# A change to a kernel

A Trainium2 kernel in raw Bass. Each change is traced through the code before it is run; then its result is given, and at the end why.

## The inputs

From the reference program:

~~~python
kernel_name = 'mk_recurrent_d2_jaxref_r8_0a98ec'
~~~

The reference program's inputs, by name, type and shape:

~~~text
L0_attn_x: float32 [4, 512, 256]
L0_attn_wq: float32 [256, 2048]
L0_attn_wk: float32 [256, 512]
L0_attn_wv: float32 [256, 64]
L0_attn_wo: float32 [256, 256]
L0_ffn_w_gate_up: float32 [2048, 256]
L0_ffn_w_proj: float32 [256, 1024]
L1_attn_Wq: float32 [256, 256]
L1_attn_bq: float32 [256]
L1_attn_Wk: float32 [256, 256]
L1_attn_bk: float32 [256]
L1_attn_Wv: float32 [256, 256]
L1_attn_bv: float32 [256]
L1_attn_Wo: float32 [256, 256]
L1_attn_bo: float32 [256]
L1_ffn_W0: float32 [1024, 256]
L1_ffn_bias0: float32 [1024]
L1_ffn_W1: float32 [256, 1024]
L1_ffn_bias1: float32 [256]
~~~

## The kernel

This version passes the check below. Parts that the changes do not touch are left out, as marked.

~~~python
import numpy as np
import concourse.bass as bass
from concourse import mybir
from contextlib import ExitStack
F32 = mybir.dt.float32
F32R = mybir.dt.float32r
BF16 = mybir.dt.bfloat16
F16 = mybir.dt.float16
ALU = mybir.AluOpType
ACT = mybir.ActivationFunctionType
AX = mybir.AxisListType
P = 128
B, SEQ, DIM = 4, 512, 256
TT = SEQ // P
DC = DIM // P
EPS = 1e-5
NH, NKV, DQK, DV = 16, 4, 128, 16
REP = NH // NKV
WIN, FRONT = 64, 32
SCALE0 = 1.0 / float(np.sqrt(np.float32(DQK)))
WKEYS = WIN + P
UNIT_W = WKEYS + FRONT
MASKED = -1e30
SLOT = 32
DVE1 = DV + 1
HID = 1024
HC = HID // P
# ... lines 28 to 30 left out
GH = 4
NG = NH // GH
SCALE1 = 1.0 / float(np.sqrt(HD))
DATA_ROWS = 3 * SLOT + HD
MROW = DATA_ROWS
RSQRT = 13
S16 = SEQ // 32
class Signal:
    def __init__(self, sem, per):
        self.sem, self.per = sem, per
# ... lines 41 to 48 stand in the diff
    jobs += [("xt", 1, c) for c in range(DC)]
    jobs += [("qk", 0), ("qk", 1), ("v1", 0), ("v1", 1)]
    jobs += [("dup", i) for i in range(4)] + [("qk", 2), ("qk", 3)]
    jobs += [("dup", i) for i in range(4, HC)] + [("mt", 0)]
    for g in range(NG):
        jobs += ([("mt", g + 1)] if g + 1 < NG else []) + [("down", g)]
# ... lines 55 to 67 stand in the diff
        def sb(name, shape, dt=F32):
            return ctx.enter_context(nc.sbuf_tensor(name, shape, dt))
        def sem(name):
            return ctx.enter_context(nc.semaphore(name))
        def sig(name, per):
            return Signal(sem(name), per)
        wrope = sb("wrope", [P, 5, DC, DQK])
        wv_sb = sb("wv_sb", [P, DC, NKV * DV])
        wo0_sb = sb("wo0_sb", [P, NKV, DIM])
        wguT = sb("wguT", [P, DC, 2 * HID], F32R)
        wpT = sb("wpT", [P, HC, DIM])
        w1q_sb = sb("w1q_sb", [P, DC, DIM])
        w1k_sb = sb("w1k_sb", [P, DC, DIM])
        w1v_sb = sb("w1v_sb", [P, DC, DIM])
        wo1_sb = sb("wo1_sb", [P, 2, DIM])
        w0T = sb("w0T", [P, 3, DC, HID], BF16)
        w1T = sb("w1T", [P, 3, HC, DIM], BF16)
        bqk_sb = sb("bqk_sb", [P, 4])
        b0_sb = sb("b0_sb", [P, HC])
# ... lines 87 to 89 left out
        cos_sb = sb("cos_sb", [P, SEQ])
        sin_sb = sb("sin_sb", [P, SEQ])
        mask_first = sb("mask_first", [P, P])
        mask_rest = sb("mask_rest", [P, UNIT_W])
        ident = sb("ident", [P, P])
        identb = sb("identb", [P, P], BF16)
        ones1 = sb("ones1", [P, 1])
        X = sb("X", [P, 2, TT, DIM])
# ... lines 98 to 104 left out
        H = sb("H", [P, HC, SEQ])
        th = sb("th", [P, 2, SEQ])
# ... lines 107 to 122 left out
        def cut(at, *dims):
            n = int(np.prod(dims))
            names = "abcd"[:len(dims)]
            v = region[:, at:at + n]
            if len(dims) == 1:
                return v
            return v.rearrange(f"p ({' '.join(names)}) -> p {' '.join(names)}",
                               **{c: d for c, d in zip(names, dims)})
# ... lines 131 to 140 left out
        P1 = cut(0, 8, SEQ)
        Tn = cut(4096, 2, HD, GH * (S16 // 2))
        Y = cut(5120, 2, SEQ)
        x16 = cut(6144, SEQ).bitcast(F16).rearrange("p (c n) -> p c n", c=DC)
        TE1 = cut(11008, TT, DIM)
        e16 = F.bitcast(F16)
        stage = cut(7680, 2, 2, SEQ).bitcast(F32R)
        WCOL = 2 * HID * DIM // P + DIM * HID // P
# ... lines 149 to 164 stand in the diff
        jobs = misc_jobs()
        at = {name: n for n, name in enumerate(jobs)}
        misc_full = sig("misc_full", len(jobs))
# ... lines 168 to 173 left out
        wrope_loaded = [sig(f"wrope_loaded{k}", 16 * NKV) for k in range(5)]
        NDEAL = 8
        spilled = sig("spilled", 32)
# ... lines 177 to 182 stand in the diff
        fraw_loaded = sem("fraw_loaded")
        kr_ones = sem("kr_ones")
        const_set = sem("const_set")
# ... lines 186 to 189 left out
        xhi_ready = sig("xhi_ready", DC)
# ... lines 191 to 226 left out
        wt_full, wt_freed = sem("wt_full"), sem("wt_freed")
        tern_act = sem("tern_act")
        tern_scaled = sem("tern_scaled")
        tern_marked = sem("tern_marked")
        tern_step = [sem("tern_dve"), sem("tern_pool")]
# ... lines 232 to 238 stand in the diff
                "xt": lambda: [(xnT_ready, DC + n + 1) if name[1] else (xlo_ready, n + 1)],
                "v0": lambda: [(v0_ready, 2)],
                "rope": lambda: [(swap_done, 2 * n + 2)],
                "gate": lambda: [(gate_done, n + 1)],
                "up": lambda: [(h_ready, n + 1)],
                "proj": lambda: [(f_ready, n + 1)],
                "wo0": lambda: [(sg_step, n + 1)],
# ... lines 246 to 254 left out
        def misc_take(pe, b, name):
            n = at[name] - 3
            for signal, count in released(jobs[n]):
                if n >= 0:
                    pe.wait_ge(signal.sem, signal.at(b, count))
                elif b > 0:
                    pe.wait_ge(signal.sem, signal.at(b - 1, count))
        def misc_done(ins, name):
            ins.then_inc(misc_full.sem, 1)
        def misc_wait(eng, b, name):
            eng.wait_ge(misc_full.sem, misc_full.at(b, at[name] + 1))
# ... lines 266 to 272 stand in the diff
            return ap.unsqueeze(2).broadcast_to([P, PG, GS])
        block = ctx.enter_context(nc.Block())
        @block.sync
# ... lines 276 to 282 stand in the diff
                    .then_inc(x_loaded[b % 2].sem, 16)
            def load_wrope(b, r):
                if r >= 5:
                    sp.wait_ge(cos_done.sem, cos_done.at(b, r - 4))
                elif b:
                    sp.wait_ge(cos_done.sem, cos_done.at(b - 1, 5 * NKV + r - 4))
                sp.dma_start(wrope[:, r % 5], A["wrope"][r].rearrange("(c p) n -> p c n", p=P))\
                    .then_inc(wrope_loaded[r % 5].sem, 16)
            def spill(b, j):
                sp.wait_ge(hi_ready.sem, hi_ready.at(b, 2 * j + 2))
                sp.wait_ge(lo_ready.sem, lo_ready.at(b, 2 * j + 2))
                sp.dma_start(scratch[j], stage.bitcast(F32)).then_inc(spilled.sem, 16)
            def deal(b, g):
                sp.wait_ge(spilled.sem, spilled.at(b, 16 * (g // 2 + 1)))
                if g >= 2 or b:
                    sp.wait_ge(o_full.sem, o_full.at(b, NKV + g - 1 if g >= 2 else 0))
# ... lines 299 to 305 left out
            def max_rows(b, g):
                sp.wait_ge(mrhi_ready.sem, mrhi_ready.at(b, g + 1))
                sp.wait_ge(mrlo_ready.sem, mrlo_ready.at(b, g + 1))
                for part in range(2):
                    row = MROW + part
                    sp.dma_start(Qr[row:row + 1, g % 2, :, :].bitcast(F32)
                                 .rearrange("o h (t c) -> o (h t) c", c=P), mr[:, part, :].bitcast(F32)).then_inc(m_loaded[g % 2].sem, 16)
            def store(b, t):
# ... lines 314 to 324 stand in the diff
                sp.dma_start(tern_raw[i].rearrange("p (r d) -> p r d", d=src.shape[2]), src)\
# ... lines 326 to 354 stand in the diff
                        load_wrope(b + 1, r)
                spill(b, 0)
                deal(b, 0)
# ... lines 358 to 366 left out
            for k in range(2):
                sp.wait_ge(out_stored[k].sem, out_stored[k].at(B // 2, 0))
        @block.gpsimd
# ... lines 370 to 378 stand in the diff
                g, i = r // 5, r % 5
                dst = kT[:, g % 2, :] if i == 0 else qT[:, g % 2, i - 1, :]
                pool.wait_ge(swap_done.sem, swap_done.at(b, 2 * (r + 1)))
                nc.gpsimd.tensor_tensor(sw[:, r % 2, :], sw[:, r % 2, :], sin_sb[:, :], ALU.mult)\
# ... lines 383 to 385 left out
                nc.gpsimd.tensor_tensor(dst, dst, sw[:, r % 2, :], ALU.add)\
                    .then_inc(rope_done.sem, 1)
            def squares(b, i):
                pool.wait_ge(h_ready.sem, h_ready.at(b, i + 1))
                if i == 0:
                    nc.gpsimd.tensor_tensor(sq[:, 1, :], H[:, 0, :], H[:, 0, :], ALU.mult)\
                        .then_inc(sq_step.sem, 1)
                    return
                pool.wait_ge(sq_step.sem, sq_step.at(b, 2 * i - 1))
                nc.gpsimd.tensor_tensor(sq[:, 0, :], H[:, i, :], H[:, i, :], ALU.mult)\
                    .then_inc(sq_step.sem, 1)
# ... lines 397 to 450 stand in the diff
                    j = n - 8
# ... lines 452 to 463 stand in the diff
                    misc_wait(act, b, name)
                    nc.scalar.activation(xnT[:, c, :], misc(name)[:, :], ACT.Copy)\
                        .then_inc(xnT_ready.sem, 1)
                    if layer == 0:
                        nc.scalar.activation(xnT_hi[:, c, :], misc(name)[:, :], ACT.Copy)\
                            .then_inc(xhi_ready.sem, 1)
            def swap(b, r):
                act.wait_ge(cos_done.sem, cos_done.at(b, r + 1))
                if b or r >= 2:
                    act.wait_ge(rope_done.sem, rope_done.at(b, max(r - 1, 0)))
                src = misc(("rope", r))
                nc.scalar.activation(sw[0:64, r % 2, :], src[64:128, :], ACT.Copy)\
                    .then_inc(swap_done.sem, 1)
                nc.scalar.activation(sw[64:128, r % 2, :], src[0:64, :], ACT.Copy)\
                    .then_inc(swap_done.sem, 1)
# ... lines 479 to 491 left out
            def half_tanh(b, i):
                misc_wait(act, b, ("gate", i))
                if b or i >= 2:
                    act.wait_ge(h_ready.sem, h_ready.at(b, max(i - 1, 0)))
                nc.scalar.activation(th[:, i % 2, :], misc(("gate", i))[:, :], ACT.Tanh, scale=0.5)\
                    .then_inc(th_ready.sem, 1)
            def high_part(b, j):
# ... lines 499 to 502 left out
                dst = stage[:, j % 2, 0, :]
                if j % 2 == 0:
                    src = src.rearrange("p (q s) -> p q s", s=S16)
                    dst = dst.rearrange("p (s q) -> p q s", s=S16)
                nc.scalar.activation(dst, src, ACT.Identity, bias=bqk_sb[:, j:j + 1])\
# ... lines 508 to 535 stand in the diff
                        .then_inc(te_ready.sem, 1)
                xnT_copies(b, 1)
                high_part(b, 0)
                high_part(b, 1)
                for i in range(HC):
# ... lines 541 to 544 left out
                    nc.scalar.activation(H16[:, i, 0:SEQ], misc(("dup", i))[:, :], ACT.Gelu,
                                         bias=b0_sb[:, i:i + 1]).then_inc(gelu_done.sem, 1)
# ... lines 547 to 551 left out
                for g in range(NG):
                    for i in range(4 * GH):
                        n = 4 * GH * g + i
                        act.wait_ge(t_full.sem, t_full.at(b, L0T + n + 1))
                        nc.scalar.activation(P1[:, n % 8, :], t_bank[n % 2][:, :], ACT.Exp, scale=SCALE1)\
# ... lines 557 to 559 left out
                    act.wait_ge(e_ready.sem, e_ready.at(b, g + 1))
                    nc.scalar.activation(TE1[:, g, :], e16[:, g, 0:DIM], ACT.Tanh, scale=0.5)\
# ... lines 562 to 588 stand in the diff
                    name = ("xt", layer, c)
                    misc_take(pe, b, name)
                    for t in range(TT):
                        mm = nc.tensor.transpose(misc(name)[:, t * P:(t + 1) * P],
                                                 xn[:, t, c * P:(c + 1) * P], ident[:, :])
                    misc_done(mm, name)
                pe.wait_ge(xnT_ready.sem, xnT_ready.at(b, (layer + 1) * DC))
            def product(b, name, lhs, width=SEQ):
                misc_take(pe, b, name)
                for c in range(DC):
                    mm = nc.tensor.matmul(misc(name)[:, 0:width], lhs(c), xnT[:, c, :],
                                          start=(c == 0), stop=(c == DC - 1))
                misc_done(mm, name)
            def rope_job(b, r):
                g, i = r // 5, r % 5
                pe.wait_ge(wrope_loaded[i].sem, wrope_loaded[i].at(b, 16 * (g + 1)))
                product(b, ("rope", r), lambda c: wrope[:, i, c, :])
            def values0(b):
                name = ("v0",)
                misc_take(pe, b, name)
                w = NKV * DV
                places = [(0, P, 0, 0)]
                for t in range(1, TT):
                    places += [(t, P, 0, t * P - WIN), (TT - 1 + t, WIN, 0, t * P + WIN),
                               (TT - 1 + t, FRONT, WIN, 0)]
                for tile, m, at, tok in places:
                    for c in range(DC):
                        mm = nc.tensor.matmul(misc(name)[at:at + m, tile * w:(tile + 1) * w],
                                              xnT[:, c, tok:tok + m], wv_sb[:, c, :],
                                              start=(c == 0), stop=(c == DC - 1))
                misc_done(mm, name)
            def scores0(b, u):
                g, t = u // TT, u % TT
                for h in range(REP):
# ... lines 623 to 629 left out
                    dst = s_bank[h // 2][:, (h % 2) * 256:(h % 2) * 256 + UNIT_W]
                    q = qT[:, g % 2, h, t * P:(t + 1) * P]
                    if t == 0:
                        mm = nc.tensor.matmul(dst[:, 0:P], q, kT[:, g % 2, 0:P], start=True, stop=True)
# ... lines 634 to 638 left out
                    if h % 2 == 1:
                        mm.then_inc(s_full.sem, 1)
            def turn_probs0(b, u):
# ... lines 642 to 647 left out
                for h in range(REP):
                    mm = nc.tensor.transpose(t_bank[0][:, h * P:(h + 1) * P], Sm[:, u % 2, h, 0:P],
                                             ident[:, :])
                mm.then_inc(t_full.sem, 1)
                if t:
# ... lines 653 to 656 left out
                    for h in range(REP):
                        mm = nc.tensor.transpose(t_bank[1][0:UNIT_W - P, h * P:(h + 1) * P],
                                                 Sm[:, u % 2, h, P:UNIT_W], ident[:, :])
                    mm.then_inc(t_full.sem, 1)
            def attend0(b, u):
# ... lines 662 to 671 left out
                for tile, m, k in blocks:
                    for h in range(REP):
                        mm = nc.tensor.matmul(o_bank[h * SLOT:h * SLOT + DVE1, t * P:(t + 1) * P],
                                              V0[0:m, tile, g, :], PT[0:m, u % 2, k, h * P:(h + 1) * P],
                                              start=(k == 0), stop=(k == len(blocks) - 1))
                if t == TT - 1:
                    mm.then_inc(o_full.sem, 1)
            def token_rows(b, name, lhs, rhs, n, first=None):
                misc_take(pe, b, name)
                if first:
                    first()
                for c in range(n):
                    mm = nc.tensor.matmul(misc(name)[:, 0:DIM], lhs(c), rhs(c),
                                          start=(c == 0), stop=(c == n - 1))
# ... lines 686 to 692 stand in the diff
                    for n, (part, c) in enumerate((part, c) for part in (xnT_hi, xnT_lo) for c in range(DC)):
# ... lines 694 to 714 stand in the diff
                        turn_probs0(b, s - 1)
                    if s >= 2:
# ... lines 717 to 722 left out
                pe.wait_ge(h_ready.sem, h_ready.at(b, HC))
                for t in range(TT):
                    rows = slice(t * P, (t + 1) * P)
                    name = ("proj", t)
                    token_rows(b, name, lambda c: H[:, c, rows], lambda c: wpT[:, c, :], HC,
                               first=sums_of_squares if t == 0 else None)
                pe.wait_ge(ot_ready.sem, ot_ready.at(b, NKV))
                for t in range(TT):
                    rows = slice(t * P, (t + 1) * P)
# ... lines 732 to 739 stand in the diff
                    w = (w1q_sb, w1k_sb)[j % 2]
                    product(b, ("qk", j), lambda c: w[:, c, (j // 2) * P:(j // 2 + 1) * P])
                qk_job(0)
                qk_job(1)
                for j in range(2):
                    misc_take(pe, b, ("v1", j))
                    for t in range(2):
                        tok = (2 * j + t) * P
                        for c in range(DC):
                            mm = nc.tensor.matmul(misc(("v1", j))[:, t * DIM:(t + 1) * DIM],
# ... lines 750 to 752 left out
                pe.wait_ge(x16_ready.sem, x16_ready.at(b, DC))
                def up1_job(i):
                    name = ("dup", i)
                    misc_take(pe, b, name)
                    for n, (k, c) in enumerate((k, c) for k in range(3) for c in range(DC)):
                        mm = nc.tensor.matmul(misc(name)[:, :], w0T[:, k, c, i * P:(i + 1) * P],
# ... lines 759 to 790 left out
                def attend1(g, i):
# ... lines 792 to 796 left out
                    mm = nc.tensor.matmul(o_bank[h * SLOT:h * SLOT + DVE1, :], V1[:, k, GH * g + h, :],
                                          P1[:, n % 8, :], start=(k == 0), stop=(k == TT - 1))
                    if i == 4 * GH - 1:
                        mm.then_inc(o_full.sem, 1)
# ... lines 801 to 807 left out
                for g in range(NG):
# ... lines 809 to 822 left out
                    pe.wait_ge(gelu_done.sem, gelu_done.at(b, HC))
# ... lines 824 to 826 left out
                for t in range(TT):
                    rows = slice(t * P, (t + 1) * P)
                    token_rows(b, ("wo1", t), lambda c: Y[:, c, rows], lambda c: wo1_sb[:, c, :], 2)
        @block.vector
        def _(dve):
            nc.vector.memset(ones_rows, 1.0).then_inc(const_set, 1)
            nc.vector.memset(ones1[:, :], 1.0).then_inc(const_set, 1)
            nc.vector.memset(V0[:, :, :, DV:DVE1], 1.0).then_inc(const_set, 1)
# ... lines 835 to 841 stand in the diff
                        lambda: nc.vector.tensor_scalar(tscl[i], tsum[i], 1.0 / GS, None, ALU.mult),
                        lambda: nc.vector.tensor_scalar(tscl[i], tscl[i], 1e-8, None, ALU.max),
                        lambda: nc.vector.tensor_scalar(tthr[i], tscl[i], 257.0 / 512.0, None, ALU.mult))):
                    link().then_inc(tern_scaled, 1)
                    dve.wait_ge(tern_scaled, 4 * n + k + 1)
            def quantise(i):
                w, a, s = tern_w[0], tern_a[0], tern_s[0]
                q = tern_q[:, i * PIECE:(i + 1) * PIECE]
                for n, (out_, in0, in1, op) in enumerate((
                        (grouped(a), grouped(a), spread(tthr[i]), ALU.is_gt),
                        (a, a, s, ALU.mult),
# ... lines 853 to 876 stand in the diff
                chain = [
                    lambda: nc.vector.tensor_scalar(v, src, scale, eps, ALU.mult, ALU.add),
# ... lines 879 to 888 left out
                for n, link in enumerate(chain):
                    link().then_inc(signal.sem, 1)
                    dve.wait_ge(signal.sem, signal.at(b, base + n + 1))
            def layernorm(b, layer):
                k, base = b % 2, layer * (2 * TT + RSQRT)
                if layer == 0:
                    dve.wait_ge(x_loaded[k].sem, x_loaded[k].at(b // 2, 16))
                for t in range(TT):
                    if layer == 1:
                        dve.wait_ge(x1_ready.sem, x1_ready.at(b, t + 1))
                    nc.vector.bn_stats(stats[:, t, :], X[:, k, t, :]).then_inc(ln_step.sem, 1)
                dve.wait_ge(ln_step.sem, ln_step.at(b, base + TT))
                for t in range(TT):
                    nc.vector.bn_aggr(meanvar[:, t, :], stats[:, t, :]).then_inc(ln_step.sem, 1)
                dve.wait_ge(ln_step.sem, ln_step.at(b, base + 2 * TT))
                rsqrt(meanvar[:, :, 1], 1.0, EPS, ln_step, b, base + 2 * TT)
                if b or layer:
                    dve.wait_ge(xnT_ready.sem, xnT_ready.at(b, layer * DC))
# ... lines 907 to 910 left out
            def low_rows(b):
                for c in range(DC):
                    misc_wait(dve, b, ("xt", 0, c))
                    dve.wait_ge(xhi_ready.sem, xhi_ready.at(b, c + 1))
                    nc.vector.tensor_tensor(xnT_lo[:, c, :], misc(("xt", 0, c))[:, :], xnT_hi[:, c, :],
                                            ALU.subtract).then_inc(xlo_ready.sem, 1)
            def values0(b):
                misc_wait(dve, b, ("v0",))
                src = misc(("v0",))[:, 0:(2 * TT - 1) * NKV * DV]\
                    .rearrange("p (t g d) -> p t g d", g=NKV, d=DV)
                nc.vector.tensor_copy(V0[:, 0:TT, :, 0:DV], src[:, 0:TT]).then_inc(v0_ready.sem, 1)
                m = UNIT_W - P
                nc.vector.tensor_copy(V0[0:m, TT:, :, 0:DV], src[0:m, TT:]).then_inc(v0_ready.sem, 1)
            def times_cos(b, r):
                g, i = r // 5, r % 5
                dst = kT[:, g % 2, :] if i == 0 else qT[:, g % 2, i - 1, :]
                misc_wait(dve, b, ("rope", r))
                nc.vector.tensor_tensor(dst, misc(("rope", r))[:, :], cos_sb[:, :], ALU.mult)\
                    .then_inc(cos_done.sem, 1)
# ... lines 930 to 941 left out
            def first_blocks(b, u):
                dve.wait_ge(t_full.sem, t_full.at(b, t_index(u, 0) + 1))
                nc.vector.tensor_copy(PT[:, u % 2, 0, :], t_bank[0][:, :]).then_inc(pt1_ready.sem, 1)
            def gate(b, i):
                misc_wait(dve, b, ("gate", i))
                dve.wait_ge(th_ready.sem, th_ready.at(b, i + 1))
                nc.vector.scalar_tensor_tensor(out=th[:, i % 2, :], in0=th[:, i % 2, :], scalar=1.0,
                                               in1=misc(("gate", i))[:, :], op0=ALU.add, op1=ALU.mult)\
                    .then_inc(gate_done.sem, 1)
            def times_up(b, i):
                misc_wait(dve, b, ("up", i))
                dve.wait_ge(gate_done.sem, gate_done.at(b, i + 1))
                nc.vector.tensor_tensor(H[:, i, :], misc(("up", i))[:, :], th[:, i % 2, :], ALU.mult)\
                    .then_inc(h_ready.sem, 1)
# ... lines 956 to 969 left out
            def outputs1(b, g):
                v = turn_outputs(b, NKV + g)[:, :, 0:HD].rearrange("p (k s) d -> p k s d", k=2)
                dst = Tn[:, :, :, g * 8:(g + 1) * 8].rearrange("p k d s -> p k s d")
                r = rden[:, :].rearrange("p (k s) -> p k s", k=2).unsqueeze(3)\
                    .broadcast_to([P, 2, S16 // 2, HD])
                nc.vector.tensor_tensor(dst, v, r, ALU.mult).then_inc(o_step.sem, 1)
# ... lines 976 to 980 left out
            def add_residual(b, t, sg_count, done):
                dve.wait_ge(sg_step.sem, sg_step.at(b, sg_count))
                x = X[:, b % 2, t, :]
                nc.vector.scalar_tensor_tensor(out=x, in0=F[:, t, :], scalar=0.5, in1=x,
                                               op0=ALU.mult, op1=ALU.add).then_inc(done.sem, 1)
# ... lines 986 to 1003 stand in the diff
                        for r in rope_at(s):
                            times_cos(b, r)
# ... lines 1006 to 1012 stand in the diff
                    src = misc(("proj", t))
                    misc_wait(dve, b, ("proj", t))
                    if t == 0:
                        rsqrt(src[:, DIM:DIM + TT], 1.0 / HID, 4 * EPS_RMS, fr_step, b, 0)
# ... lines 1017 to 1020 left out
                for t in range(TT):
                    misc_wait(dve, b, ("wo0", t))
                    dve.wait_ge(g_ready.sem, g_ready.at(b, t + 1))
                    nc.vector.tensor_tensor(F[:, t, :], misc(("wo0", t))[:, 0:DIM], TE0[:, t, :], ALU.mult)\
# ... lines 1025 to 1027 left out
                for c in range(DC):
                    dve.wait_ge(xnT_ready.sem, xnT_ready.at(b, DC + c + 1))
# ... lines 1030 to 1057 left out
                def negate_max(g):
                    dve.wait_ge(mx1_done.sem, mx1_done.at(b, 4 * GH * (g + 1)))
# ... lines 1060 to 1063 left out
                    nc.vector.tensor_tensor(mr[:, 1, :], misc(("mt", g))[0:4 * GH, 0:P], mr[:, 0, :],
                                            ALU.subtract).then_inc(mrlo_ready.sem, 1)
# ... lines 1066 to 1086 left out
                for t in range(TT):
                    misc_wait(dve, b, ("wo1", t))
                    nc.vector.tensor_tensor(F[:, t, :], misc(("wo1", t))[:, 0:DIM], bo_bc[:, :], ALU.add)\
# ... lines 1090 to 1099 left out
    first = ((j <= i) & (j > i - WIN)) | ((j < FRONT) & (j <= i - WIN))
# ... lines 1101 to 1119 left out
    wo0 = np.zeros((NKV, REP, SLOT, DIM), np.float32)
    wo0[:, :, :DV] = np.asarray(L0_attn_wo).reshape(NKV, REP, DV, DIM)
    wo1 = np.asarray(L1_attn_Wo).reshape(2, S16 // 2, NG, GH, DIM).transpose(0, 3, 2, 1, 4)
# ... lines 1123 to 1134 left out
    arrays, A = {}, {}
# ... lines 1136 to 1138 left out
        A[name] = nc.dram_tensor("in_" + name, a.shape, mybir.dt.from_np(a.dtype), kind="ExternalInput").ap()
# ... lines 1140 to 1143 left out
~~~

## The check

Each version is built for the chip and then run in the instruction-level simulator with its race detector on. The run must end, and the outputs must be finite and agree with the reference within bounds. A version can fail by a data race, a semaphore race, a deadlock, NaN or inf, wrong values, a read of memory that it has not written, or a refusal by the build. The simulator fills memory that was never written with NaN and refuses most reads of bytes that still belong to an earlier tile.

## Change 1, to the kernel above

~~~diff
--- before.py
+++ after.py
@@ -41,8 +41,7 @@
     def at(self, b, count):
         return b * self.per + count
 def misc_jobs():
-    jobs = [("xt", 0, c) for c in range(DC)] + [("v0",)]
-    jobs += [("rope", 0), ("rope", 1), ("gate", 0), ("rope", 2), ("up", 0), ("rope", 3), ("rope", 4)]
+    jobs = [("xt", 0, c) for c in range(DC)] + [("rope", r) for r in range(5)] + [("v0",)]
     for s in range(NKV * TT):
         jobs += [("rope", r) for r in rope_at(s)] + ffn_at(s)
     jobs += [("proj", t) for t in range(TT)] + [("wo0", t) for t in range(TT)]
@@ -55,13 +54,15 @@
     jobs += [("wo1", t) for t in range(TT)]
     assert len(jobs) % 3 == 0
     return jobs
+FFN_PER_UNIT = [0, 0, 0, 2, 0, 1, 1, 2, 0, 1, 1, 2, 2, 2, 2, 0]
 def ffn_at(s):
-    return [("gate" if s % 2 == 0 else "up", s // 2 + 1)] if s // 2 + 1 < HC else []
+    n = sum(FFN_PER_UNIT[:s])
+    return [(("gate", "up")[k % 2], k // 2) for k in range(n, n + FFN_PER_UNIT[s])]
 def rope_at(s):
     g, t = s // TT, s % TT
     if g + 1 >= NKV:
         return []
-    return ([5 * (g + 1)] if t == 0 else []) + [5 * (g + 1) + 1 + t]
+    return [5 * (g + 1) + i for i in ((0, 1), (2,), (3, 4), ())[t]]
 def build(nc, A, out):
     ctx = ExitStack()
     with ctx:
@@ -149,16 +150,23 @@
         PIECE = 1024
         NGU, NPIECE = 2 * HID * DIM // P // PIECE, WCOL // PIECE
         PG = PIECE // GS
-        tern_raw = [cut(11008 + 1024 * (i % 2), PIECE) for i in range(NGU)]
-        tern_raw += [X[:, 1, :, :].rearrange("p t d -> p (t d)"), H[:, 6:8, :].rearrange("p c n -> p (c n)")]
+        TERN_ORDER = [0, 4, 2, 1, 5, 3]
+        x_slot1 = X[:, 1, :, :].rearrange("p t d -> p (t d)")
+        wp_flat = wpT[:, :, :].rearrange("p c n -> p (c n)")
+        w0_flat, w1_flat = (w[:, :, :, :].rearrange("p k a b -> p (k a b)") for w in (w0T, w1T))
+        raw_room = [x_slot1, th[:, :, :].rearrange("p t n -> p (t n)"), wp_flat[:, 0:PIECE],
+                    wp_flat[:, PIECE:2 * PIECE], x_slot1, wp_flat[:, 0:PIECE]]
+        tern_raw = [raw_room[TERN_ORDER.index(i)] for i in range(NPIECE)]
         tern_w, tern_a, tern_s = (
-            [cut(base + 512 * n, PIECE // 2).bitcast(BF16) for base in (6144, 7936)] for n in range(3))
-        tern_q = H[:, 0:6, :].rearrange("p c n -> p (c n)").bitcast(BF16)
-        tsum = [cut(7680 + 40 * i, PG) for i in range(NPIECE)]
-        tthr = [cut(7696 + 40 * i, PG) for i in range(NPIECE)]
-        tscl = [cut(7712 + 40 * i, PG // 2).bitcast(BF16) for i in range(NPIECE)]
-        ones_rows = cut(9472, SEQ)[0:2]
-        fraw = cut(11008, 2048)
+            [w1_flat[:, (3 * k + n) * PIECE:(3 * k + n + 1) * PIECE] for k in range(2)] for n in range(3))
+        tern_q = w0_flat
+        small = H[:, HC - 1, :]
+        tsum = [small[:, 0 + 40 * i:0 + 40 * i + PG] for i in range(NPIECE)]
+        tthr = [small[:, 16 + 40 * i:16 + 40 * i + PG] for i in range(NPIECE)]
+        tscl = [small[:, 32 + 40 * i:32 + 40 * i + PG // 2].bitcast(BF16) for i in range(NPIECE)]
+        ones_rows = H[0:2, HC - 2, :]
+        fraw = x_slot1
+        N_F = 4
         scratch = nc.dram_tensor("scratch", (2, P, 2, 2, SEQ), F32, kind="Internal").ap()
         bank = [ctx.enter_context(nc.psum_tensor(f"bank{i}", [P, 512], F32)) for i in range(8)]
         s_bank, t_bank, o_bank, m_bank = bank[0:2], bank[2:4], bank[4], bank[5:8]
@@ -177,6 +185,8 @@
         dealt = [sig(f"dealt{k}", 2 * 16 * NDEAL) for k in range(2)]
         m_loaded = [sig(f"m_loaded{k}", 2 * 32) for k in range(2)]
         out_stored = [sig(f"out_stored{k}", 16 * TT) for k in range(2)]
+        ident_loaded = sem("ident_loaded")
+        tables_loaded = sem("tables_loaded")
         w_loaded = sem("w_loaded")
         w1_loaded = sem("w1_loaded")
         tern_loaded = [sem(f"tern_loaded{i}") for i in range(NPIECE)]
@@ -232,7 +242,7 @@
         tern_ready = [sem("tern_gu"), sem("tern_p")]
         f_part = sem("f_part")
         f_part_act = sem("f_part_act")
-        N_W, N_W1 = 13, 4
+        N_TAB, N_W, N_W1 = 3, 9, 4
         def released(name):
             kind, n = name[0], name[-1]
             return {
@@ -266,7 +276,12 @@
         def t_index(u, second):
             g, t = u // TT, u % TT
             return g * (2 * TT - 1) + (2 * t - 1 + second if t else 0)
-        TERN_ACT_ORDER = [0, 4, 1, 5, 2, 3]
+        def turn(i):
+            return [k for k in TERN_ORDER if (k >= NGU) == (i >= NGU)].index(i)
+        TURNS = [0, 1, 4, 5, 2, 3, 6, 7, 8, 9, 10, 11]
+        TURN_UNITS = (3, 6)
+        def turn_job(n):
+            return at[ffn_at(TURN_UNITS[n // 6])[0]] + n % 6
         def grouped(ap):
             return ap.rearrange("p (g e) -> p g e", e=GS)
         def spread(ap):
@@ -276,7 +291,7 @@
         def _(sp):
             def load_x(b):
                 if b == 1:
-                    sp.wait_ge(tern_act, 3 * NPIECE)
+                    sp.wait_ge(f_part, 2 * N_F)
                 if b >= 2:
                     sp.wait_ge(out_stored[b % 2].sem, out_stored[b % 2].at(b // 2, 0))
                 sp.dma_start(X[:, b % 2], A["x"][b].rearrange("(t p) d -> p t d", p=P))\
@@ -314,11 +329,11 @@
                 sp.wait_ge(x2_ready.sem, x2_ready.at(b, t + 1))
                 sp.dma_start(out[b, t * P:(t + 1) * P, :], X[:, b % 2, t, :])\
                     .then_inc(out_stored[b % 2].sem, 16)
-            def load_piece(i):
-                rows = PIECE // DIM
+            def load_piece(n):
+                i, rows = TERN_ORDER[n], PIECE // DIM
+                if n >= 4:
+                    sp.wait_ge(tern_act, 3 * (0 if n == 4 else 2) + 1)
                 if i < NGU:
-                    if i >= 2:
-                        sp.wait_ge(tern_act, 3 * TERN_ACT_ORDER.index(i - 2) + 1)
                     src = A["wgu"].rearrange("(r p) d -> p r d", p=P)[:, i * rows:(i + 1) * rows, :]
                 else:
                     src = A["wp"].rearrange("(r p) d -> p r d", p=P)[:, i - NGU:i - NGU + 1, :]
@@ -326,29 +341,38 @@
                     .then_inc(tern_loaded[i], 16)
             def load_ffn1(n):
                 if n == 0:
-                    sp.wait_ge(tern_act, 3 * NPIECE)
+                    sp.wait_ge(tern_act, 3 * 4 + 1)
                 else:
-                    sp.wait_ge(f_part, 2)
-                src = A["w0T" if n == 0 else "w1T"].rearrange("(c p) n -> p c n", p=P)
-                sp.dma_start(fraw.rearrange("p (c n) -> p c n", n=src.shape[2]), src).then_inc(fraw_loaded, 16)
+                    sp.wait_ge(f_part, 2 * n)
+                src = A["w0T" if n < 2 else "w1T"].rearrange("(c p) n -> p c n", p=P)
+                c = src.shape[1] // 2
+                sp.dma_start(fraw.rearrange("p (c n) -> p c n", n=src.shape[2]),
+                             src[:, (n % 2) * c:(n % 2 + 1) * c, :]).then_inc(fraw_loaded, 16)
             load_x(0)
+            load_wrope(0, 0)
+            load_wrope(0, 1)
             load_piece(0)
+            load_wrope(0, 2)
+            load_wrope(0, 3)
+            load_wrope(0, 4)
             load_piece(1)
-            load_piece(4)
-            for r in range(5):
-                load_wrope(0, r)
-            load_piece(5)
             load_piece(2)
+            load_piece(3)
             sp.wait_ge(const_set, 7)
             for k in range(2):
                 for h in range(GH):
                     sp.dma_start(Kr[MROW:MROW + 2, k, h, :].bitcast(F32), ones_rows).then_inc(kr_ones, 16)
-            load_piece(3)
-            load_ffn1(0)
-            load_ffn1(1)
+            load_piece(4)
             for b in range(B):
                 for r in range(5, 5 * NKV):
                     load_wrope(b, r)
+                    if b == 0 and r == 9:
+                        load_piece(5)
+                    if b == 0 and r == 13:
+                        load_ffn1(0)
+                if b == 0:
+                    for n in range(1, N_F):
+                        load_ffn1(n)
                 if b + 1 < B:
                     load_x(b + 1)
                     for r in range(5):
@@ -370,9 +394,6 @@
         def _(pool):
             def chunks(ap):
                 return ap.rearrange("(c p) n -> p c n", p=P)
-            for dst, src in ((w1q_sb, "w1q"), (w1k_sb, "w1k"), (w1v_sb, "w1v")):
-                pool.dma_start(dst[:, :, :], chunks(A[src])).then_inc(w1_loaded, 16)
-            pool.dma_start(wo1_sb[:, :, :], chunks(A["wo1"])).then_inc(w1_loaded, 16)
             nc.gpsimd.memset(Qr[:, :, :, :].bitcast(F32), 0.0).then_inc(const_set, 1)
             nc.gpsimd.memset(Kr[:, :, :, :].bitcast(F32), 0.0).then_inc(const_set, 1)
             def rotate(b, r):
@@ -397,54 +418,62 @@
                 pool.wait_ge(sq_step.sem, sq_step.at(b, 2 * i))
                 add = nc.gpsimd.tensor_tensor(sq[:, 1, :], sq[:, 1, :], sq[:, 0, :], ALU.add)
                 add.then_inc((sq_ready if i == HC - 1 else sq_step).sem, 1)
-            for i in range(NGU, NPIECE):
+            def ternary(i):
                 w, a, s = tern_w[1], tern_a[1], tern_s[1]
-                pool.wait_ge(tern_act, 3 * TERN_ACT_ORDER.index(i) + 3)
-                pool.wait_ge(tern_marked, i - NGU + 1)
+                pool.wait_ge(tern_act, 3 * TERN_ORDER.index(i) + 3)
+                pool.wait_ge(tern_marked, turn(i) + 1)
                 q = tern_q[:, i * PIECE:(i + 1) * PIECE]
                 for n, (out_, in0, in1, op) in enumerate((
                         (a, a, s, ALU.mult),
                         (grouped(a), grouped(a), spread(tscl[i]), ALU.mult),
                         (a, a, w, ALU.subtract))):
                     nc.gpsimd.tensor_tensor(out_, in0, in1, op).then_inc(tern_step[1], 1)
-                    pool.wait_ge(tern_step[1], 3 * (i - NGU) + n + 1)
+                    pool.wait_ge(tern_step[1], 3 * turn(i) + n + 1)
                 nc.gpsimd.tensor_tensor(q, w, a, ALU.add).then_inc(tern_ready[1], 1)
-            pool.wait_ge(w_loaded, 16 * N_W)
+            pool.wait_ge(tables_loaded, 16 * N_TAB)
             for b in range(B):
                 for r in range(5):
                     rotate(b, r)
+                if b == 0:
+                    for dst, src in ((w1q_sb, "w1q"), (w1k_sb, "w1k"), (w1v_sb, "w1v")):
+                        pool.dma_start(dst[:, :, :], chunks(A[src])).then_inc(w1_loaded, 16)
+                    pool.dma_start(wo1_sb[:, :, :], chunks(A["wo1"])).then_inc(w1_loaded, 16)
+                    ternary(TERN_ORDER[1])
                 for s in range(NKV * TT):
                     for r in rope_at(s):
                         rotate(b, r)
+                    if b == 0 and s == 3:
+                        ternary(TERN_ORDER[4])
                     if s % 2 == 1:
                         squares(b, s // 2)
         @block.scalar
         def _(act):
-            for dst, src in ((wv_sb, "wv"), (wo0_sb, "wo0")):
-                act.dma_start(dst[:, :, :], A[src].rearrange("(c p) n -> p c n", p=P)).then_inc(w_loaded, 16)
-            for dst, src in ((cos_sb, "cos"), (sin_sb, "sin"), (mask_first, "mask_first"),
-                             (mask_rest, "mask_rest"), (ident, "ident"), (bqk_sb, "bqk"), (b0_sb, "b0")):
+            act.dma_start(ident[:, :], A["ident"]).then_inc(ident_loaded, 16)
+            for dst, src in ((cos_sb, "cos"), (sin_sb, "sin")):
+                act.dma_start(dst[:, :], A[src]).then_inc(tables_loaded, 16)
+            act.dma_start(wv_sb[:, :, :], A["wv"].rearrange("(c p) n -> p c n", p=P)).then_inc(tables_loaded, 16)
+            for dst, src in ((mask_first, "mask_first"), (mask_rest, "mask_rest"), (identb, "identb"),
+                             (bqk_sb, "bqk"), (b0_sb, "b0")):
                 act.dma_start(dst[:, :], A[src]).then_inc(w_loaded, 16)
-            act.dma_start(identb[:, :], A["identb"]).then_inc(w_loaded, 16)
             for dst, src in ((bv_bc, "bv"), (bo_bc, "bo"), (b1_bc, "b1")):
                 act.dma_start(dst[:, :], A[src].partition_broadcast(P)).then_inc(w_loaded, 16)
+            act.dma_start(wo0_sb[:, :, :], A["wo0"].rearrange("(c p) n -> p c n", p=P)).then_inc(w_loaded, 16)
             def prepare(n):
-                i = TERN_ACT_ORDER[n]
+                i = TERN_ORDER[n]
                 own = i >= NGU
                 act.wait_ge(tern_loaded[i], 16)
-                if own and n > 1:
-                    act.wait_ge(tern_ready[1], i - NGU)
-                elif not own and i:
-                    act.wait_ge(tern_ready[0], i)
+                if turn(i):
+                    act.wait_ge(tern_ready[own], turn(i))
                 nc.scalar.activation(tern_w[own], tern_raw[i], ACT.Copy).then_inc(tern_act, 1)
                 act.wait_ge(tern_act, 3 * n + 1)
                 nc.scalar.activation(tern_a[own], tern_w[own], ACT.Abs).then_inc(tern_act, 1)
                 nc.scalar.activation(tern_s[own], tern_w[own], ACT.Sign).then_inc(tern_act, 1)
             prepare(0)
             prepare(1)
-            def turned_weights(n):
-                act.wait_ge(wt_full, n + 1)
-                src = t_bank[n % 2][:, 0:256].bitcast(BF16)
+            def turned_weights(k):
+                n = TURNS[k]
+                act.wait_ge(wt_full, k + 1)
+                src = m_bank[turn_job(k) % 3][:, 0:256].bitcast(BF16)
                 if n < 8:
                     dst = wguT[:, n % 2, (n // 2) * 512:(n // 2) * 512 + 512]
                 else:
@@ -452,12 +481,14 @@
                     dst = wpT[:, 2 * j:2 * j + 2, :]
                     src = src.rearrange("p (c n) -> p c n", c=2)
                 nc.scalar.activation(dst, src, ACT.Copy).then_inc(wt_freed, 1)
-            def split_ffn1(n):
-                parts = (w0T, w1T)[n][:, :, :, :].rearrange("p k a b -> p k (a b)")
-                act.wait_ge(fraw_loaded, 16 * (n + 1))
-                nc.scalar.activation(parts[:, 0, :], fraw, ACT.Copy).then_inc(f_part_act, 1)
-                act.wait_ge(f_part, 2 * n + 1)
-                nc.scalar.activation(parts[:, 1, :], fraw, ACT.Copy).then_inc(f_part_act, 1)
+            def split_ffn1(n, k):
+                part = (w0T, w1T)[n // 2][:, :, :, :].rearrange("p k a b -> p k (a b)")\
+                    [:, k, (n % 2) * PIECE:(n % 2 + 1) * PIECE]
+                if k == 0:
+                    act.wait_ge(fraw_loaded, 16 * (n + 1))
+                else:
+                    act.wait_ge(f_part, 2 * n + 1)
+                nc.scalar.activation(part, fraw, ACT.Copy).then_inc(f_part_act, 1)
             def xnT_copies(b, layer):
                 for c in range(DC):
                     name = ("xt", layer, c)
@@ -508,28 +539,28 @@
                     .then_inc(hi_ready.sem, 1)
             for b in range(B):
                 xnT_copies(b, 0)
-                swap(b, 0)
-                swap(b, 1)
+                for r in range(5):
+                    swap(b, r)
                 if b == 0:
-                    for n in range(2, NPIECE):
-                        prepare(n)
-                    for n in range(WCOL // 512):
-                        turned_weights(n)
-                    split_ffn1(0)
-                    split_ffn1(1)
-                half_tanh(b, 0)
-                for r in range(2, 5):
-                    swap(b, r)
+                    prepare(2)
+                    act.wait_ge(w_loaded, 16 * N_W)
                 for s in range(NKV * TT + 1):
                     if s < NKV * TT:
                         exps(b, s)
                         for r in rope_at(s):
                             swap(b, r)
+                        if b == 0 and s in TURN_UNITS:
+                            for k in range(6):
+                                turned_weights(6 * TURN_UNITS.index(s) + k)
                         for kind, i in ffn_at(s):
                             if kind == "gate":
                                 half_tanh(b, i)
                     if s >= 1:
                         second_blocks(b, s - 1)
+                    if b == 0 and 1 <= s <= 3:
+                        prepare(s + 2)
+                    if b == 0 and 8 <= s < 8 + 2 * N_F:
+                        split_ffn1((s - 8) // 2, s % 2)
                 for t in range(TT):
                     act.wait_ge(f_ready.sem, f_ready.at(b, t + 1))
                     nc.scalar.activation(TE0[:, t, :], F[:, t, :], ACT.Tanh, scale=0.5)\
@@ -562,27 +593,26 @@
                         .then_inc(te_ready.sem, 1)
         @block.tensor
         def _(pe):
-            pe.wait_ge(w_loaded, 16 * N_W)
-            pe.wait_ge(const_set, 7)
-            def turn_weights():
-                for n in range(WCOL // 512):
+            pe.wait_ge(ident_loaded, 16)
+            def turn_weights(k):
+                n = TURNS[k]
+                pe.wait_ge(tern_ready[0], 3 if k < 6 else NGU)
+                if n >= 8:
+                    pe.wait_ge(tern_ready[1], NPIECE - NGU)
+                if k % 6 < 3:
+                    misc_take(pe, 0, jobs[turn_job(k)])
+                else:
+                    pe.wait_ge(wt_freed, k - 2)
+                dst = m_bank[turn_job(k) % 3][:, 0:256].bitcast(BF16)
+                for j in range(4):
                     if n < 8:
-                        pe.wait_ge(tern_ready[0], n // 2 + 1)
+                        row = (n // 2) * 4 + j
+                        src = tern_q[:, row * DIM + (n % 2) * P:row * DIM + (n % 2) * P + P]
                     else:
-                        pe.wait_ge(tern_ready[1], NPIECE - NGU)
-                    if n >= 2:
-                        pe.wait_ge(wt_freed, n - 1)
-                    dst = t_bank[n % 2][:, 0:256].bitcast(BF16)
-                    for j in range(4):
-                        if n < 8:
-                            row = (n // 2) * 4 + j
-                            src = tern_q[:, row * DIM + (n % 2) * P:row * DIM + (n % 2) * P + P]
-                        else:
-                            at_ = 2 * HID * DIM // P + (j % 2) * HID + (2 * (n - 8) + j // 2) * P
-                            src = tern_q[:, at_:at_ + P]
-                        mm = nc.tensor.transpose(dst[:, j * P:(j + 1) * P], src, identb[:, :])
-                    mm.then_inc(wt_full, 1)
-                pe.wait_ge(wt_freed, WCOL // 512)
+                        at_ = 2 * HID * DIM // P + (j % 2) * HID + (2 * (n - 8) + j // 2) * P
+                        src = tern_q[:, at_:at_ + P]
+                    mm = nc.tensor.transpose(dst[:, j * P:(j + 1) * P], src, identb[:, :])
+                mm.then_inc(wt_full, 1)
             def turn_rows(b, layer):
                 pe.wait_ge(xn_ready.sem, xn_ready.at(b, (layer + 1) * TT))
                 for c in range(DC):
@@ -686,7 +716,6 @@
                 misc_done(mm, name)
             for b in range(B):
                 turn_rows(b, 0)
-                values0(b)
                 def ffn_job(kind, i):
                     name, col = (kind, i), (kind == "up") * HID + i * P
                     misc_take(pe, b, name)
@@ -694,21 +723,25 @@
                         mm = nc.tensor.matmul(misc(name)[:, :], wguT[:, c, col:col + P], part[:, c, :],
                                               start=(n == 0), stop=(n == 2 * DC - 1))
                     misc_done(mm, name)
-                rope_job(b, 0)
-                rope_job(b, 1)
+                for r in range(5):
+                    rope_job(b, r)
                 if b == 0:
-                    turn_weights()
+                    pe.wait_ge(tables_loaded, 16 * N_TAB)
+                values0(b)
+                if b == 0:
+                    pe.wait_ge(w_loaded, 16 * N_W)
+                    pe.wait_ge(const_set, 7)
                 pe.wait_ge(xlo_ready.sem, xlo_ready.at(b, DC))
-                ffn_job("gate", 0)
-                rope_job(b, 2)
-                ffn_job("up", 0)
-                rope_job(b, 3)
-                rope_job(b, 4)
                 for s in range(NKV * TT + 2):
                     if s < NKV * TT:
                         scores0(b, s)
                         for r in rope_at(s):
                             rope_job(b, r)
+                        if b == 0 and s in TURN_UNITS:
+                            first = 6 * TURN_UNITS.index(s)
+                            for k in range(6):
+                                turn_weights(first + k)
+                            pe.wait_ge(wt_freed, first + 6)
                         for kind, i in ffn_at(s):
                             ffn_job(kind, i)
                     if 1 <= s <= NKV * TT:
@@ -732,8 +765,8 @@
                     token_rows(b, ("wo0", t), lambda g: OT0[:, g, rows], lambda g: wo0_sb[:, g, :], NKV)
                 if b == 0:
                     pe.wait_ge(w1_loaded, 16 * N_W1)
-                    pe.wait_ge(f_part, 4)
-                    pe.wait_ge(f_part_act, 4)
+                    pe.wait_ge(f_part, 2 * N_F)
+                    pe.wait_ge(f_part_act, 2 * N_F)
                     pe.wait_ge(kr_ones, 16 * 2 * GH)
                 turn_rows(b, 1)
                 def qk_job(j):
@@ -835,7 +868,7 @@
             nc.vector.memset(V1[:, :, :, HD:DVE1], 1.0).then_inc(const_set, 1)
             nc.vector.memset(o_bank[:, :], 0.0).then_inc(const_set, 1)
             def scales(i):
-                n = TERN_ACT_ORDER.index(i)
+                n = TERN_ORDER.index(i)
                 dve.wait_ge(tern_act, 3 * n + 3)
                 for k, link in enumerate((
                         lambda: nc.vector.tensor_reduce(tsum[i], grouped(tern_a[i >= NGU]), AX.X, ALU.add),
@@ -853,24 +886,24 @@
                         (grouped(a), grouped(a), spread(tscl[i]), ALU.mult),
                         (a, a, w, ALU.subtract))):
                     nc.vector.tensor_tensor(out_, in0, in1, op).then_inc(tern_step[0], 1)
-                    dve.wait_ge(tern_step[0], 4 * i + n + 1)
+                    dve.wait_ge(tern_step[0], 4 * turn(i) + n + 1)
                 nc.vector.tensor_tensor(q, w, a, ALU.add).then_inc(tern_ready[0], 1)
-            def ternary():
-                for i in TERN_ACT_ORDER:
-                    scales(i)
-                    if i < NGU:
-                        quantise(i)
-                    else:
-                        a = grouped(tern_a[1])
-                        nc.vector.tensor_tensor(a, a, spread(tthr[i]), ALU.is_gt).then_inc(tern_marked, 1)
-            def split_ffn1(n):
-                parts = (w0T, w1T)[n][:, :, :, :].rearrange("p k a b -> p k (a b)")
-                dve.wait_ge(f_part_act, 2 * n + 1)
-                nc.vector.tensor_tensor(fraw, fraw, parts[:, 0, :], ALU.subtract).then_inc(f_part, 1)
-                dve.wait_ge(f_part_act, 2 * n + 2)
-                dve.wait_ge(f_part, 2 * n + 1)
-                nc.vector.tensor_tensor(parts[:, 2, :], fraw, parts[:, 1, :], ALU.subtract).then_inc(f_part, 1)
-            dve.wait_ge(w_loaded, 16 * N_W)
+            def ternary(n):
+                i = TERN_ORDER[n]
+                scales(i)
+                if i < NGU:
+                    quantise(i)
+                else:
+                    a = grouped(tern_a[1])
+                    nc.vector.tensor_tensor(a, a, spread(tthr[i]), ALU.is_gt).then_inc(tern_marked, 1)
+            def split_ffn1(n, k):
+                parts = (w0T, w1T)[n // 2][:, :, :, :].rearrange("p k a b -> p k (a b)")\
+                    [:, :, (n % 2) * PIECE:(n % 2 + 1) * PIECE]
+                dve.wait_ge(f_part_act, 2 * n + k + 1)
+                if k == 1:
+                    dve.wait_ge(f_part, 2 * n + 1)
+                nc.vector.tensor_tensor((fraw, parts[:, 2, :])[k], fraw, parts[:, k, :], ALU.subtract)\
+                    .then_inc(f_part, 1)
             def rsqrt(src, scale, eps, signal, b, base):
                 v, h, a = (newton[:, n, :] for n in range(3))
                 y, ints = rstd[:, :], lambda ap: ap.bitcast(mybir.dt.int32)
@@ -986,18 +1019,15 @@
             layernorm(0, 0)
             for b in range(B):
                 low_rows(b)
+                if b == 0:
+                    dve.wait_ge(tables_loaded, 16 * N_TAB)
+                for r in range(5):
+                    times_cos(b, r)
                 values0(b)
-                times_cos(b, 0)
-                times_cos(b, 1)
                 if b == 0:
-                    ternary()
-                    split_ffn1(0)
-                    split_ffn1(1)
-                gate(b, 0)
-                times_cos(b, 2)
-                times_up(b, 0)
-                times_cos(b, 3)
-                times_cos(b, 4)
+                    ternary(0)
+                    ternary(1)
+                    dve.wait_ge(w_loaded, 16 * N_W)
                 for s in range(NKV * TT + 2):
                     if s < NKV * TT:
                         mask_and_max(b, s)
@@ -1006,7 +1036,13 @@
                     if 1 <= s <= NKV * TT:
                         first_blocks(b, s - 1)
                     for kind, i in ffn_at(s) if s < NKV * TT else ():
+                        if (b, kind, i) == (0, "up", 0):
+                            dve.wait_ge(kr_ones, 16 * 2 * GH)
                         (gate if kind == "gate" else times_up)(b, i)
+                    if b == 0 and s in (0, 2, 3, 4):
+                        ternary({0: 2, 2: 3, 3: 4, 4: 5}[s])
+                    if b == 0 and 8 <= s < 8 + 2 * N_F:
+                        split_ffn1((s - 8) // 2, s % 2)
                     if s >= TT + 1 and (s - TT - 1) % TT == 0:
                         outputs0(b, (s - TT - 1) // TT)
                 for t in range(TT):
~~~

### Trace

1. The hunks, in order.
- `misc_jobs`: the five group-0 ropes precede v0, and gate0/up0 move into the unit loop.
- `FFN_PER_UNIT`, `ffn_at`, `rope_at`: new pacing per unit s.
- Ternary scratch: raw pieces go to X slot 1, `th` and `wpT`; w/a/s to `w1T`; `tern_q` to `w0T`; scales and `ones_rows` to H; `fraw` to X slot 1.
- New semaphores `ident_loaded` and `tables_loaded`; `N_TAB, N_W = 3, 9`.
- `turn`, `TURNS`, `TURN_UNITS`, `turn_job`: weight turns borrow `m_bank`.
- SP: new piece order, FFN1 weights in four loads.
- Pool: w1 DMAs move; `ternary` is called before the loop and at s = 3.
- ACT: swaps 0..4 come first; prepares, turned weights and splits move into the loop.
- PE: turns at s = 3 and 6; waits moved.
- DVE: `ternary(n)` and `split_ffn1(n, k)` move into the loop, with a `kr_ones` wait before up0.

2. Job positions. `FFN_PER_UNIT` sums to 16, which is 2·HC, and `rope_at` gives 2+1+2+0 = 5 per group, so the job total is unchanged and `len(jobs) % 3 == 0` keeps its value. Positions are xt 0-1, rope0-4 at 2-6, v0 at 7; s=0 rope5,6 at 8,9; s=1 rope7 at 10; s=2 rope8,9 at 11,12; s=3 gate0, up0 at 13,14; s=4 rope10,11 at 15,16; s=5 rope12, gate1 at 17,18; s=6 rope13,14, up1 at 19,20,21; s=7 gate2, up2 at 22,23.

3. Does the raw-piece reuse race? `TERN_ORDER = [0,4,2,1,5,3]`. Load 4 goes to X slot 1 after `tern_act` 1 (copy of prepare 0). Load 5 goes to `wp_flat[:, 0:PIECE]` after 7 (copy of prepare 2). `load_ffn1(0)` waits for 13 (copy of prepare 4), and `load_x(1)` waits for `f_part` 8. Each wait covers the last reader of that slot.

4. Can scratch in `w0T`, `w1T` or H be overwritten while live? `split_ffn1` starts on ACT at s = 8, after `turned_weights(11)` waited `wt_full` 12. PE issued that turn after `tern_ready[0]` 4 and `tern_ready[1]` 2, so the Pool and DVE readers are finished. `tern_q` needs 6·1024 bf16 and `w0T` holds 3·2·1024. `ones_rows` is protected by DVE's `kr_ones` wait before the first `times_up` write to H. These close.

5. Are the borrowed banks safe? Turns 0..2 call `misc_take` for jobs 13, 14, 15, waiting on the releases of 10, 11, 12. Turns 3..5 wait `wt_freed` k-2 = 1, 2, 3, and PE ends with `wt_freed` 6. The next batch takes jobs 21..23 and waits on jobs 18..20. Memory is ordered; what remains is whether every awaited release can happen.

6. Progress to s = 3. Prepare 2 needs `tern_ready[0]` 1, from DVE `ternary(0)` before the loop. Prepare 3 (ACT s = 1) needs 2, from DVE at s = 0. Prepare 4 (ACT s = 2) needs `tern_ready[1]` 1, from Pool before its loop. DVE `ternary(3)` at s = 2 gives `tern_ready[0]` 3, which the first PE turns need. No cycle here.

7. Pool's loop has the rotations of unit s and then, unchanged, `if s % 2 == 1: squares(b, s // 2)`. `squares(b, i)` begins `pool.wait_ge(h_ready.sem, h_ready.at(b, i + 1))`, and `h_ready` rises once per `times_up`. Before the change up0 preceded the loop and up(i) was at s = 2i-1, so squares(i) at s = 2i+1 was always behind it. Now up0 is at s = 3 and up1 at s = 6, while Pool asks for them at s = 1 and s = 3. Is this only a stall?

8. First trip, squares(0) at Pool s = 1. Rotations 0..7 precede it, so `rope_done` is 8. `swap(b, r)` waits `rope_done.at(b, max(r - 1, 0))`: swap 8 needs 7 and swap 9 needs 8. Both are met, and s = 3 has no rope, so ACT reaches `half_tanh(0)`. Job 15's take needs rope9's release, also available. up0 runs, `h_ready` becomes 1, and Pool resumes. This one is merely a stall.

9. Next trip. Pool at s = 2 rotates 8 and 9, giving `rope_done` 10. At s = 3 it runs the ternary of piece 5, whose mark comes from DVE at s = 3, then enters squares(1), waiting for `h_ready` 2. Rotations 10 and 11 are at s = 4, behind that wait on the same engine stream.

10. ACT meanwhile. At s = 4 swap 10 needs `rope_done` 9 and swap 11 needs 10: both met. At s = 5 swap 12 needs `max(12 - 1, 0)` = 11, that is rotation 10. The counter stands at 10 and only Pool raises it. The ACT order at s = 5 is `exps`, `swap(12)`, then `half_tanh(1)`.

11. Can up1 arrive without swap 12? `times_up(b, 1)` waits `gate_done` 2; `gate(b, 1)` waits `th_ready` 2, which comes from `half_tanh(1)`, behind swap 12 on ACT. PE also stops: at s = 6 rope14 (job 20) takes the bank of job 17, rope12, whose release is `swap_done` 2·12+2 = 26, again swap 12. The second turn batch and up1 (job 21) stand after that. Two paths lead to the same block.

12. The cycle: Pool squares(1) → `h_ready` 2 → up1 and gate1 → `half_tanh(1)` → ACT swap 12 → `rope_done` 11 → rotation 10 → Pool squares(1). Do left-out lines 383 to 385 alter this? They stand between the rotation's product and its final add; the printed final add increments `rope_done` by one, and the r-1 bound fits two `sw` slots at one count per rotation. The semaphore starts empty in batch 0, so no previous batch helps.

13. Remaining places. DVE's later `kr_ones` wait is fed by SP after `const_set` 7 (two Pool memsets and five DVE memsets), with no dependency on the cycle. The wguT halves match: turns 0..5 fill pieces 0, 2 and 1, which are all gates and up0..3.

14. Weighing: buffers and banks appear ordered, and the circular wait in batch 0 is independent of timing, because each engine follows its own stream. The forecast is a deadlock, with Pool in squares(1) and ACT in swap 12.

Verdict before the run: it deadlocks (chance of passing: 4 in 100).

### Result

The version deadlocked.

~~~text
DeadlockException: Deadlock detected!
simulate(): machine quiescent with 32 timeline(s) still parked — deadlock:
  core 0 I-104: parked on SemWait { wait: SyncWait { sync_type: semaphore, id: 139, ant_name: Some("cos_done"), wait_mode: sem_ge_imm, wait_value: Some(14), wait_reg: None }, receive_overhead_ns: 0 }
  core 0 I-1248: parked on SemWait { wait: SyncWait { sync_type: semaphore, id: 142, ant_name: Some("rope_done"), wait_mode: sem_ge_imm, wait_value: Some(11), wait_reg: None }, receive_overhead_ns: 8 }
[cut]
~~~

## Trying a fix

Steps 9 to 12 found it: `rope_done` 11 is ACT's swap 12. `cos_done` 14 is SP's wait for wrope load 18, blocked downstream. The message is cut. Pool must follow `ffn_at`, placing each square with its `up` job after that unit's rotations.

~~~diff
--- before.py
+++ after.py
@@ -445,6 +445,7 @@
                     if b == 0 and s == 3:
                         ternary(TERN_ORDER[4])
-                    if s % 2 == 1:
-                        squares(b, s // 2)
+                    for kind, i in ffn_at(s):
+                        if kind == "up":
+                            squares(b, i)
         @block.scalar
         def _(act):
~~~

Squares 0 to 7 now fall at units 3, 6, 7, 10, 11, 12, 13 and 14, each once and in order, so the `sq_step` counts stay. At unit 6 Pool has already done rotations 10 to 14, which frees swap 12. Bank releases traced onward come from earlier units. The risk is a hidden fault in the moved scratch or an ordering inside left-out lines, but every printed wait appears to close, which favours a pass. Chance of passing: 83 in 100.

The patched version passed the check.

The run confirms that batch 0's circular wait is gone; the patched version was not run on a chip. The patch cures the fault, keeps the new pacing and adds no wait. Pool now asks for each `up` in its own unit, which leaves less slack behind it. Of "rotations 10 to 14, which frees swap 12", rotation 10 alone frees it. One forecast reading is wrong: not all bank releases come from earlier units, since the turns at jobs 22 and 23 await ropes 13 and 14 of the same unit 6.

## Why change 1 failed

An engine runs its stream in order, so a consumer may wait for a product only where nothing behind that wait feeds the product. Before the change `up` i stood one or more units ahead of `squares(b, i)`, and the fixed odd-unit formula was safe.

By the code the waits are unsatisfiable in program order, and the Trainium skill's hang-debugging page lists such waits as a cause of hangs, so a chip would hang too; not run.

The trace in hindsight. The forecast of a deadlock was right, and steps 9 to 12 decided it. Recounted, the job positions, the turn jobs 13 and 21, `swap_done` 26 and the load waits 1, 7 and 13 all agree with the code. Step 12 touched left-out lines in the rotation; the message's wait for 11 on `rope_done` fits its reading. The printed part of the message does not show Pool's own wait; that Pool stood in squares(1) rests on the code and on the patch, which moves only those calls. The patched version alters only Pool's `squares` calls, which supports the buffer and bank findings of steps 3 to 5 in the simulator.

To carry over. When a schedule table moves a producer to later units, recount every consumer loop still paced by the old formula, and check what its in-order engine holds up behind the wait, here the rotations that the producer's own chain needs.
